# A change to a kernel

A Trainium2 kernel in raw Bass. Each change is traced through the code before it is run; then its result is given, and at the end why.

## The inputs

The reference program's inputs, by name, type and shape:

~~~text
x: float32 [4, 256, 256]
ctx_2048: float32 [4, 1601, 256]
mask_BxS2_bk0: bool [4, 1601]
L0_ffn_Wr: float32 [256, 8]
L0_ffn_Wg: float32 [8, 256, 256]
L0_ffn_Wu: float32 [8, 256, 256]
L0_ffn_Wd: float32 [8, 256, 256]
L1_xattn_W_qkv: float32 [768, 256]
L1_xattn_W_o: float32 [256, 256]
L1_xattn_beta_q: float32 []
L1_xattn_beta_k: float32 []
L1_xattn_gate: float32 []
L1_xattn_log_tau: float32 []
L1_ffn_w1: float32 [1024, 256]
L1_ffn_w2: float32 [256, 1024]
~~~

## The kernel

This version passes the check below. Parts that the changes do not touch are left out, as marked.

~~~python
from contextlib import ExitStack
import numpy as np
import concourse.bass as bass
from concourse import mybir
F32 = mybir.dt.float32
F32R = mybir.dt.float32r
BF16 = mybir.dt.bfloat16
U8 = mybir.dt.uint8
U32 = mybir.dt.uint32
ALU = mybir.AluOpType
ACT = mybir.ActivationFunctionType
AX = mybir.AxisListType
P = 128
B, S, D = 4, 256, 256
M = 1601
E = 8
F = 256
H4 = 1024
TOPK = 54
KC = D // P
NT = B * S // P
TB = S // P
EPS = 1e-5
SCALE = float(D) ** -0.5
# ... lines 25 to 31 stand in the diff
UNITS = [[m for m in range(4 * u, 4 * u + 4) if m < NMC] for u in range(-(-NMC // 4))]
NU = len(UNITS)
HALF = -(-M // 2)
# ... lines 35 to 43 stand in the diff
    s = [("pairs", t)]
    for i in range(len(h)):
        s.append(h[i])
# ... lines 47 to 53 stand in the diff
            if todo:
                step = todo.pop(0)
                s.append(step)
# ... lines 57 to 60 left out
        while ("cut", t) not in s:
            fill(1)
# ... lines 63 to 69 stand in the diff
            return [(t, c) for t in tiles for c in range(NKC)]
        return [(t, c) for c in range(NKC) for t in tiles]
# ... lines 72 to 77 stand in the diff
                s.extend([("max1", t), ("exp1", t)])
            if i % 2:
                fill(fills)
    def values(l, tiles, fills, between=()):
# ... lines 82 to 84 left out
        for n, unit in enumerate(units):
            s.append(("pvm", *unit))
            if n + 2 < len(units):
                s.extend([("pT", *units[n + 2]), ("pTe", *units[n + 2])])
            if n == 1:
                s.extend(between)
            if unit[2] == NU - 1:
# ... lines 92 to 104 stand in the diff
                fill(fills)
    def readout(t, fills, between=()):
        values(3, [t], fills, between)
        s.append(("wo", t))
        fill(5)
        s.append(("x3", t))
    def ffn(t):
        return [[("st4", t), ("rs4", t)], [("xq", t)], [("q4", t), ("q4e", t)],
                [("up", t, 0), ("gelu", t, 0), ("up", t, 1), ("gelu", t, 1)], [("gq", t)],
                [("h4T", t), ("h4e", t)], [("dn", t), ("fin", t)], [("store", t)]]
    def experts(b, tiles, extra, fills):
# ... lines 116 to 122 stand in the diff
            for chain, late in chains:
                if 0 <= e - late < E - 1:
                    s.extend(chain[e - late])
            s.extend(extra.get(e, []))
            busy = any(0 <= e - late < E and chain[e - late][0][0] in ("xq", "gq") for chain, late in chains)
            fill(0 if busy else fills)
        for i in range(TB):
            s.extend([("down", b, E - 1, i), ("upd", b, E - 1, i)])
        for chain, late in chains:
            for group in chain[E - late:] if late else chain[E - 1:]:
                s.extend(group)
# ... lines 134 to 140 stand in the diff
    s.append(("wrs",))
    values(1, (0, 1), 0, [("r1", 0)])
    s.extend(norm(2, 0))
# ... lines 144 to 190 left out
    for group in ffn(NT - 2):
        s.extend(group)
        fill(2)
    finish(NT - 1)
    readout(NT - 1, 1)
# ... lines 196 to 202 stand in the diff
    return {step: n + 1 for n, step in enumerate(step for step in STEPS if step[0] in ops)}
# ... lines 204 to 209 stand in the diff
for _step in STEPS:
    if _step[0] in ("router", "wqs", "down", "qT", "wo", "dn"):
# ... lines 212 to 215 left out
T_BY, S_BY, O_BY = list(T_USE), list(S_USE), list(O_USE)
PT_USE = {step[1:]: i for i, step in enumerate(step for step in STEPS if step[0] == "pT")}
# ... lines 218 to 245 stand in the diff
    return [load for _, _, load in sorted(loads)]
LOADS = build_loads()
def two_layers(nc, x, ctx, ctxT, mask, Wr, Wg, Wu, Wd, WqT, WoT, beta_q, beta_k, gate, log_tau, w1T, w2T, out):
    es = ExitStack()
    with es:
        def sb(name, shape, dt=F32):
# ... lines 252 to 273 stand in the diff
        wo_sb = sb("wo_sb", [P, KC, D])
        wr_raw = sb("wr_raw", [P, KC, E])
        wr_hi = sb("wr_hi", [P, KC, E], F32R)
        wr_lo = sb("wr_lo", [P, KC, E], F32R)
        w1q = sb("w1q", [P, KC, H4], BF16)
# ... lines 279 to 285 stand in the diff
        gel_q = sb("gel_q", [P, 2, H4], BF16)
        gelT = sb("gelT", [P, 2, H4], BF16)
        fin = sb("fin", [P, 2, D])
# ... lines 289 to 298 left out
        mv4 = sb("mv4", [P, 2, 2])
        var4 = sb("var4", [P, NT])
        rstd4 = sb("rstd4", [P, NT])
# ... lines 302 to 322 left out
        scal = sb("scal", [P, 12])
# ... lines 324 to 326 left out
        xmx = sb("xmx", [P, NT])
        xinv = sb("xinv", [P, NT])
        xscl = sb("xscl", [P, NT])
# ... lines 330 to 337 left out
        T_bank = [bank("T0"), bank("T1")]
# ... lines 339 to 347 stand in the diff
        consts, pool_link = sem("consts"), sem("pool_link")
        lo_done, rstd_done, rs4_done = (sem(k) for k in ("lo_done", "rstd_done", "rs4_done"))
        hi_done, mask_done, xTe_done, pTe_done, exp1_done = (
            sem(k) for k in ("hi_done", "mask_done", "xTe_done", "pTe_done", "exp1_done"))
        silu_done, egap_done, coef_e_done, qTe_done, s3e_done = (
            sem(k) for k in ("silu_done", "egap_done", "coef_e_done", "qTe_done", "s3e_done"))
        exp3_done, aTe_done, gelu_done = (sem(k) for k in ("exp3_done", "aTe_done", "gelu_done"))
        xT_done, s1_done, pT_done, pvm_done, router_done = (
            sem(k) for k in ("xT_done", "s1_done", "pT_done", "pvm_done", "router_done"))
        G_done, U_done, down_done, wqs_done, qT_done = (
# ... lines 358 to 364 stand in the diff
            sem(k) for k in ("rt1_done", "rt2_done", "rout_taken", "mul_done", "upd_done", "coef_done"))
        wrs_done, wqa_done, wqb_done, wsum_taken, thr_done, cut_done, topmax_done = (
            sem(k) for k in ("wrs_done", "wqa_done", "wqb_done", "wsum_taken", "thr_done", "cut_done", "topmax_done"))
        x3_done, st4_done, xq_done, q4e_done, gq_done, h4e_done, fin_done = (
            sem(k) for k in ("x3_done", "st4_done", "xq_done", "q4e_done", "gq_done", "h4e_done", "fin_done"))
        block = es.enter_context(nc.Block())
        mask = mask.bitcast(U8).rearrange("(b m) -> b m", b=B)
        def t_bank(step):
            return T_bank[T_USE[step] % 2]
        def s_bank(step):
# ... lines 375 to 380 stand in the diff
        w_ints = {1: w1q[:, :, :], 2: w2q[:, :, :].rearrange("p (a k) d -> p a (k d)", a=2)}
        def pT_read(eng, l, t, u):
            eng.wait_ge(pvm_done, n("pvm", l, t, u))
        def last_x_update(eng, l, b, t):
            if l == 1:
                eng.wait_ge(x_in[b], 16)
            elif l == 2:
                eng.wait_ge(x1_done, n("x1", t))
            elif l == 3:
                eng.wait_ge(upd_done, n("upd", b, E - 1, t % TB))
        @block.sync
        def _(sp):
            x_v = x.rearrange("(t p) d -> p t d", p=P)
            sp.dma_start(x_res[:, 0:2, :], x_v[:, 0:2, :]).then_inc(x_in[0], 16)
            for kind, *key in LOADS:
# ... lines 396 to 410 stand in the diff
                    if i >= NV:
                        sp.wait_ge(pvm_done, n(*last_use_v(*V_BY[i - NV])))
                    b = a if l == 1 else a // 2
                    r, k = MROWS[UNITS[g][-1]], len(UNITS[g])
# ... lines 415 to 429 stand in the diff
                    if i >= NWD:
                        sp.wait_ge(down_done, n("down", *G_BY[i - NWD], TB - 1))
                    sp.dma_start(wd_ring[:, i % NWD, :, :], Wd[e].rearrange("(k p) d -> p k d", p=P)) \
                      .then_inc(wd_in[i % NWD], 16)
        @block.gpsimd
        def _(pool):
# ... lines 436 to 447 left out
            pool.memset(cand_l[:, :, 0:1], -BELOW_ALL).then_inc(consts, 1)
            pool.memset(row3[:, :, M:RW], BELOW_ALL).then_inc(consts, 1)
            pool.wait_ge(consts, 6 + E)
            for step in STEPS:
# ... lines 452 to 457 left out
                elif op == "rs4":
                    pool.wait_ge(st4_done, n("st4", *key))
# ... lines 460 to 470 stand in the diff
            act.dma_start(wr_raw[:, :, :], Wr.rearrange("(k p) e -> p k e", p=P)).then_inc(wr_in, 16)
            act.dma_start(wq_sb[:, :, :], WqT.rearrange("(k p) d -> p k d", p=P)).then_inc(fixed_in, 16)
            act.dma_start(wo_sb[:, :, :], WoT.rearrange("(k p) d -> p k d", p=P)).then_inc(fixed_in, 16)
            for i, v in enumerate((beta_q, beta_k, gate, log_tau)):
                act.dma_start(scal[:, i:i + 1], v.partition_broadcast(P)).then_inc(small_in, 16)
            for step in STEPS:
                op, key = step[0], step[1:]
                if op == "mask":
                    b = key[0]
                    act.wait_ge(mask_in, 16 * (b + 1))
                    if b >= 2:
                        act.wait_ge(s1e_done, n("s1e", 2 * b - 3, NKC - 1))
                    act.activation(mask_add[:, b % 2, 0:M], mask_u8[:, :], ACT.Copy, scale=-NEG, bias=NEG) \
                       .then_inc(mask_done, 1)
                    if b + 1 < B:
                        act.wait_ge(mask_done, n("mask", b))
                        act.dma_start(mask_u8[:, :], mask[b + 1:b + 2, :].partition_broadcast(P)).then_inc(mask_in, 16)
                elif op == "xTe":
# ... lines 489 to 507 stand in the diff
                    act.wait_ge(max1_done, n("max1", t))
                    row = row1[:, t % 2, 0:M]
                    act.activation(row, row, ACT.Exp, bias=nm1[:, t:t + 1], scale=SCALE,
                                   accum_out=sum1[:, t:t + 1]).then_inc(exp1_done, 1)
                elif op == "pTe":
# ... lines 513 to 517 left out
                    r, w = MROWS[UNITS[u][-1]], len(UNITS[u]) * P
# ... lines 519 to 530 stand in the diff
                    act.wait_ge(G_done, n("G", b, e))
                    if i >= NHID:
                        act.wait_ge(down_done, n("down", *G_BY[i - NHID], TB - 1))
# ... lines 534 to 538 left out
                elif op == "coef_e":
                    act.wait_ge(small_in, 64)
                    act.activation(scal[:, 4:5], scal[:, 2:3], ACT.Exp, scale=-1.0).then_inc(coef_e_done, 1)
                    act.activation(scal[:, 5:6], scal[:, 3:4], ACT.Exp).then_inc(coef_e_done, 1)
# ... lines 543 to 553 left out
                elif op == "qTe":
                    b = key[0]
                    act.wait_ge(coef_done, 1)
# ... lines 557 to 574 stand in the diff
                    act.wait_ge(thr_done, n("thr", t))
                    act.activation(fold[:, t % 2, 0:M], row3[:, t % 4, 0:M], ACT.Exp, bias=nmax3[:, t:t + 1]) \
                       .then_inc(exp3_done, 1)
                elif op == "aTe":
# ... lines 579 to 582 left out
                    act.activation(aT[:, o, :], acc(3, t, o)[:, 0:P], ACT.Copy).then_inc(aTe_done, 1)
                elif op == "gelu":
# ... lines 585 to 588 left out
                    act.activation(gel[:, t % 2, 512 * h:512 * h + 512], s_bank(("up", t, h))[:, :], ACT.Gelu,
                                   scale=xdeq[:, t:t + 1]).then_inc(gelu_done, 1)
# ... lines 591 to 597 left out
        def _(pe):
            def product(dst, a, b, first, last):
                pe.matmul(dst, a[0], b[0], start=first, stop=False)
                pe.matmul(dst, a[0], b[1], start=False, stop=False)
                return pe.matmul(dst, a[1], b[0], start=False, stop=last)
            def t_free(step):
                i = T_USE[step]
# ... lines 605 to 612 stand in the diff
                    pe.wait_ge(pTe_done, n("pTe", *key))
# ... lines 614 to 628 left out
            def o_free(step):
# ... lines 630 to 640 left out
                    pe.wait_ge(wsum_taken, n("wqs", *key))
# ... lines 642 to 648 stand in the diff
                    pe.wait_ge(fin_done, n("fin", *key))
            pe.wait_ge(consts, 6 + E)
            for step in STEPS:
                op, key = step[0], step[1:]
                if op == "xT":
# ... lines 654 to 656 left out
                    for k in range(KC):
                        for i in range(TB):
                            mm = pe.transpose(t_bank(step)[:, (TB * k + i) * P:(TB * k + i + 1) * P],
                                              xn[:, XN_USE[key] % 2, i, k * P:(k + 1) * P], ident[:, :])
                    mm.then_inc(xT_done, 1)
# ... lines 662 to 680 stand in the diff
                    t_free(step)
                    if l == 1:
                        pe.wait_ge(exp1_done, n("exp1", t))
                        src = row1[:, t % 2, :]
# ... lines 685 to 687 left out
                    for a, m in enumerate(UNITS[u]):
                        r = MROWS[m]
                        mm = pe.transpose(t_bank(step)[0:r, a * P:(a + 1) * P], src[:, m * P:m * P + r], ident[:, :])
                    mm.then_inc(pT_done, 1)
                elif op == "pvm":
# ... lines 693 to 698 left out
                    pe.wait_ge(v_in[i % NV], 16 * (i // NV + 1))
                    pe.wait_ge(pTe_done, n("pTe", *key))
                    for a, m in enumerate(UNITS[u]):
                        r = MROWS[m]
                        if l == 1:
                            mm = pe.matmul(acc(1, t)[:, 0:D], pT[0:r, j, a, :], v_ring[0:r, i % NV, a, :],
                                           start=m == 0, stop=m == NMC - 1)
                        else:
                            for o in range(KC):
                                mm = pe.matmul(acc(3, t, o)[:, 0:P], v_ring[0:r, i % NV, a, o * P:(o + 1) * P],
                                               pT[0:r, j, a, :], start=m == 0, stop=m == NMC - 1)
                    mm.then_inc(pvm_done, 1)
# ... lines 711 to 729 stand in the diff
                        dst, k0 = G_bank, 0
                    else:
                        if i:
                            pe.wait_ge(mul_done, n("mul", *G_BY[i - 1]))
                        dst, k0 = U_bank, KC
                    for f in range(F // P):
# ... lines 736 to 743 stand in the diff
                    j = E * b + e
                    o_free(step)
                    pe.wait_ge(wd_in[j % NWD], 16 * (j // NWD + 1))
                    pe.wait_ge(mul_done, n("mul", b, e))
                    for f in range(F // P):
                        mm = pe.matmul(o_bank(step)[:, 0:D], hid[:, j % NHID, f, i * P:(i + 1) * P],
                                       wd_ring[:, j % NWD, f, :], start=f == 0, stop=f == F // P - 1)
                    mm.then_inc(down_done, 1)
# ... lines 752 to 756 left out
                elif op == "qT":
                    b = key[0]
                    o_free(step)
                    pe.wait_ge(xTe_done, n("xTe", 3, b))
                    pe.wait_ge(fixed_in, 32)
# ... lines 762 to 768 stand in the diff
                    o_free(step)
                    pe.wait_ge(aTe_done, n("aTe", t, KC - 1))
                    for k in range(KC):
                        mm = pe.matmul(o_bank(step)[:, 0:D], aT[:, k, :], wo_sb[:, k, :], start=k == 0, stop=k == KC - 1)
                    mm.then_inc(wo_done, 1)
                elif op == "q4":
                    t = key[0]
                    t_free(step)
                    pe.wait_ge(xq_done, n("xq", t))
                    tb = t_bank(step)[:, :].bitcast(BF16)
                    for k in range(KC):
                        mm = pe.transpose(tb[:, k * P:(k + 1) * P], xq[:, t % 2, k * P:(k + 1) * P], ident_b[:, :])
                    mm.then_inc(q4_done, 1)
                elif op == "up":
# ... lines 783 to 786 left out
                    for k in range(KC):
                        mm = pe.matmul(s_bank(step)[:, :], xqT[:, t % 2, k, :], w1q[:, k, 512 * h:512 * h + 512],
                                       start=k == 0, stop=k == KC - 1)
                    mm.then_inc(up_done, 1)
                elif op == "h4T":
# ... lines 792 to 795 left out
                    for k in range(H4 // P):
                        mm = pe.transpose(tb[:, k * P:(k + 1) * P], gel_q[:, t % 2, k * P:(k + 1) * P], ident_b[:, :])
                    mm.then_inc(h4T_done, 1)
                elif op == "dn":
# ... lines 800 to 802 left out
                    for k in range(H4 // P):
                        mm = pe.matmul(o_bank(step)[:, 0:D], gelT[:, t % 2, k * P:(k + 1) * P], w2q[:, k, :],
                                       start=k == 0, stop=k == H4 // P - 1)
                    mm.then_inc(dn_done, 1)
        @block.vector
        def _(dve):
            links = [0]
            def link(ins):
                links[0] += 1
                ins.then_inc(dve_link, 1)
                dve.wait_ge(dve_link, links[0])
            dve.wait_ge(consts, 6 + E)
            for step in STEPS:
                op, key = step[0], step[1:]
                if op == "stats":
# ... lines 818 to 826 left out
                    dve.tensor_scalar(var_eps[:, i, :], mv[:, i, :, 1], EPS, None, ALU.add).then_inc(stats_done, 1)
                elif op == "norm":
# ... lines 829 to 831 left out
                    if i >= 2:
                        dve.wait_ge(xT_done, n("xT", *XN_BY[i - 2]))
                    for j in range(TB):
                        last = dve.tensor_scalar(xn[:, i % 2, j, :], x_res[:, 2 * b + j, :], mv[:, i % 2, j, 0:1],
# ... lines 836 to 856 stand in the diff
                    t = key[0]
                    dve.wait_ge(s1e_done, n("s1e", t, NKC - 1))
                    link(dve.tensor_reduce(mx1[:, t:t + 1], mx1c[:, t % 2, :], AX.X, ALU.max))
                    dve.tensor_scalar(nm1[:, t:t + 1], mx1[:, t:t + 1], -SCALE, None, ALU.mult).then_inc(max1_done, 1)
                elif op == "r1":
# ... lines 862 to 864 left out
                    dve.scalar_tensor_tensor(out=r1[:, t:t + 2], in0=mx1[:, t:t + 2], scalar=NEG / 16,
                                             in1=r1[:, t:t + 2], op0=ALU.is_gt, op1=ALU.mult).then_inc(r1_done, 1)
                elif op == "x1":
# ... lines 868 to 871 left out
                    dve.scalar_tensor_tensor(out=x_res[:, t, :], in0=acc(1, t)[:, 0:D], scalar=r1[:, t:t + 1],
                                             in1=x_res[:, t, :], op0=ALU.mult, op1=ALU.add).then_inc(x1_done, 1)
# ... lines 874 to 879 left out
                elif op == "rt1":
                    b = key[0]
                    dve.wait_ge(router_done, n("router", b))
                    dve.tensor_copy(logits[:, :, :].rearrange("p t e -> p (t e)"),
                                    o_bank(("router", b))[:, 0:TB * E]).then_inc(rout_taken, 1)
# ... lines 885 to 888 left out
                    dve.tensor_tensor(gap[:, :], top8[:, :, 1], top8[:, :, 0], ALU.subtract).then_inc(rt1_done, 1)
# ... lines 890 to 983 left out
                elif op == "thr":
# ... lines 985 to 988 left out
                    dve.tensor_reduce(thr3[:, t:t + 1], split_min[:, :], AX.X, ALU.max).then_inc(thr_done, 1)
# ... lines 990 to 997 left out
                elif op == "x3":
# ... lines 999 to 1001 left out
                    dve.wait_ge(upd_done, n("upd", t // 2, E - 1, t % 2))
                    dve.scalar_tensor_tensor(out=x_res[:, t, :], in0=o_bank(("wo", t))[:, 0:D], scalar=r3[:, t:t + 1],
                                             in1=x_res[:, t, :], op0=ALU.mult, op1=ALU.add).then_inc(x3_done, 1)
                elif op == "st4":
                    t = key[0]
                    dve.wait_ge(x3_done, n("x3", t))
                    link(dve.bn_stats(bn4[:, t % 2, :], x_res[:, t, :]))
                    link(dve.bn_aggr(mv4[:, t % 2, :], bn4[:, t % 2, :]))
                    dve.tensor_scalar(var4[:, t:t + 1], mv4[:, t % 2, 1:2], EPS, None, ALU.add).then_inc(st4_done, 1)
                elif op == "xq":
# ... lines 1012 to 1027 stand in the diff
                    if t >= 2:
                        dve.wait_ge(up_done, n("up", t - 2, 1))
# ... lines 1030 to 1083 left out
~~~

## The check

Each version is built for the chip and then run in the instruction-level simulator with its race detector on. The run must end, and the outputs must be finite and agree with the reference within bounds. A version can fail by a data race, a semaphore race, a deadlock, NaN or inf, wrong values, a read of memory that it has not written, or a refusal by the build. The simulator fills memory that was never written with NaN and refuses most reads of bytes that still belong to an earlier tile.

## Change 1, to the kernel above

~~~diff
--- before.py
+++ after.py
@@ -25,7 +25,8 @@
 NEG = -1.6e31
 BELOW_ALL = -3.0e38
 MAGIC = 12582912.0
-KCHUNKS = [(0, 402), (402, 400), (802, 400), (1202, 399)]
+KCHUNKS = [(0, 402), (402, 400), (802, 400), (1201, 400)]
+AGAIN = [max(0, sum(KCHUNKS[i - 1]) - c) if i else 0 for i, (c, w) in enumerate(KCHUNKS)]
 NKC = len(KCHUNKS)
 NMC = -(-M // P)
 MROWS = [min(P, M - P * m) for m in range(NMC)]
@@ -35,9 +36,9 @@
 ROUNDS_H = -(-TOPK // 8)
 ROUNDS_L = -(-(TOPK // 2) // 8)
 RW = 2 * HALF
-NK, NV, NGS, NG, NWD = 5, 5, 2, 3, 3
+NV, NGS, NG, NWD = 5, 2, 5, 3
 NHID, NPT = 3, 3
-LA = 2
+LOOK = NG - 1
 def topk_passes(t):
     h = [(op, t, r) for r in range(ROUNDS_H) for op in ("maxH", "repH")][:-1]
     l = [(op, t, r) for r in range(ROUNDS_L) for op in ("maxL", "repL")][:-1]
@@ -47,7 +48,7 @@
         if i < len(l):
             s.append(l[i])
     return s + [("thr", t)]
-def build():
+def build(pieces):
     s, todo = [], []
     def fill(n):
         for _ in range(n):
@@ -63,7 +64,7 @@
     def norm(l, b):
         return [("stats", l, b), ("rstd", l, b), ("norm", l, b)]
     def columns(l, b):
-        return [("xT", l, b), ("xTe", l, b)] + ([("xTlo", b)] if l == 2 else [])
+        return [("xT", l, b), ("xTe", l, b)] + ([("xTlo", l, b)] if l < 3 else [])
     def scores(l, b, by_tile):
         tiles = (2 * b, 2 * b + 1)
         if by_tile:
@@ -72,6 +73,8 @@
     def scores1(b, fills, between, by_tile=True):
         for i, (t, c) in enumerate(scores(1, b, by_tile)):
             s.extend([("s1", t, c), ("s1e", t, c)])
+            if t % 2:
+                split_behind("k", 1, b, c)
             if i in between:
                 s.extend(between[i])
             if c == NKC - 1:
@@ -92,13 +95,18 @@
                 s.extend([("x1", unit[1])] if l == 1 else [("aTe", unit[1], o) for o in range(KC)])
             fill(fills)
     def split(n):
-        if n < B * E:
-            s.extend([("hi", n // E, n % E), ("lo", n // E, n % E)])
+        if n < len(pieces):
+            s.extend([("hi", n), ("lo", n)])
+    def split_behind(*piece):
+        if pieces:
+            split(pieces.index(piece) + LOOK)
     def queries(b):
-        s.extend([("qT", b), ("qTe", b)])
+        s.extend([("qT", b), ("qTe", b), ("qTlo", b)])
     def scores3(b, fills):
         for i, (t, c) in enumerate(scores(3, b, True)):
             s.extend([("s3", t, c), ("s3e", t, c)])
+            if t % 2:
+                split_behind("k", 3, b, c)
             if c == NKC - 1:
                 todo.extend(topk_passes(t))
             if i % 2:
@@ -116,7 +124,7 @@
         chains = [(ffn(t), i) for i, t in enumerate(tiles)]
         for e in range(E):
             s.extend([("G", b, e), ("silu", b, e), ("U", b, e), ("mul", b, e)])
-            split(E * b + e + LA)
+            split_behind("gu", b, e)
             if e:
                 for i in range(TB):
                     s.extend([("down", b, e - 1, i), ("upd", b, e - 1, i)])
@@ -134,7 +142,7 @@
     def router(b):
         return [("router", b), ("rt1", b), ("egap", b)]
     s.extend([("mask", 0)] + norm(1, 0) + columns(1, 0) + norm(1, 1))
-    for n in range(LA):
+    for n in range(LOOK):
         split(n)
     s.extend([("mask", 1)])
     scores1(0, 0, {3: columns(1, 1)}, by_tile=False)
@@ -196,7 +204,17 @@
     for group in ffn(NT - 1):
         s.extend(group)
     return s
-STEPS = build()
+def first_uses(steps):
+    found = {}
+    for step in steps:
+        if step[0] in ("s1", "s3"):
+            found.setdefault(("k", int(step[0][1]), step[1] // 2, step[2]))
+        elif step[0] == "G":
+            found.setdefault(("gu", step[1], step[2]))
+    return list(found)
+PIECES = first_uses(build([]))
+PIECE = {k: i for i, k in enumerate(PIECES)}
+STEPS = build(PIECES)
 AT = {step: i for i, step in enumerate(STEPS)}
 assert len(AT) == len(STEPS)
 def count(*ops):
@@ -204,6 +222,11 @@
 COUNT = {op: count(op) for op in {step[0] for step in STEPS}}
 def n(op, *key):
     return COUNT[op][(op, *key)]
+def n_of(step):
+    return COUNT[step[0]][step]
+ARRIVED = []
+for _i, _k in enumerate(PIECES):
+    ARRIVED.append((ARRIVED[_i - NGS] if _i >= NGS else 0) + (32 if _k[0] == "gu" else 16))
 T_USE = {step: i for i, step in enumerate(step for step in STEPS if step[0] in ("xT", "pT", "q4", "h4T"))}
 S_USE = {step: i for i, step in enumerate(step for step in STEPS if step[0] in ("s1", "s3", "up"))}
 O_USE = {}
@@ -218,28 +241,24 @@
 PT_BY = list(PT_USE)
 XN_BY = [step[1:] for step in STEPS if step[0] == "norm"]
 XN_USE = {k: i for i, k in enumerate(XN_BY)}
-XT_BY = [step[1:] for step in STEPS if step[0] == "xT" and step[1] != 2]
+XT_BY = [step[1:] for step in STEPS if step[0] == "xT" and step[1] != 3]
 XT_USE = {k: i for i, k in enumerate(XT_BY)}
-K_BY = [(int(step[0][1]), step[1] // 2, step[2]) for step in STEPS if step[0] in ("s1", "s3") and step[1] % 2 == 0]
 V_BY = [((1, step[2] // 2, step[3]) if step[1] == 1 else (3, step[2], step[3])) for step in STEPS
         if step[0] == "pvm" and (step[1] == 3 or step[2] % 2 == 0)]
 G_BY = [(b, e) for b in range(B) for e in range(E)]
-K_USE = {k: i for i, k in enumerate(K_BY)}
 V_USE = {k: i for i, k in enumerate(V_BY)}
-def last_use_k(l, b, c):
-    return ("s%d" % l, 2 * b + 1, c)
+def last_use(kind, *key):
+    return ("s%d" % key[0], 2 * key[1] + 1, key[2]) if kind == "k" else ("U", *key)
 def last_use_v(l, a, g):
     return ("pvm", l, 2 * a + 1 if l == 1 else a, g)
 def build_loads():
     loads = []
-    for i, k in enumerate(K_BY):
-        free = AT[last_use_k(*K_BY[i - NK])] if i >= NK else -1
-        loads.append((free, AT[("s%d" % k[0], 2 * k[1], k[2])], ("k", *k)))
+    for i, k in enumerate(PIECES):
+        loads.append((AT[("lo", i - NGS)] if i >= NGS else -1, AT[("hi", i)], k))
     for i, k in enumerate(V_BY):
         free = AT[last_use_v(*V_BY[i - NV])] if i >= NV else -1
         loads.append((free, AT[("pvm", k[0], 2 * k[1] if k[0] == 1 else k[1], k[2])], ("v", *k)))
     for i, k in enumerate(G_BY):
-        loads.append((AT[("lo", *G_BY[i - NGS])] if i >= NGS else -1, AT[("hi", *k)], ("gu", *k)))
         loads.append((AT[("down", *G_BY[i - NWD], 1)] if i >= NWD else -1, AT[("down", *k, 0)], ("wd", *k)))
     for b in range(1, B):
         loads.append((-1, AT[("stats", 1, b)], ("x", b)))
@@ -252,22 +271,22 @@
             return es.enter_context(nc.sbuf_tensor(name, shape, dt))
         def sem(name):
             return es.enter_context(nc.semaphore(name))
-        k_ring = sb("k_ring", [P, NK, KC, 402])
         v_ring = sb("v_ring", [P, NV, 4, D])
-        gu_stage = sb("gu_stage", [P, NGS, 2 * KC, F])
-        gu_hi = sb("gu_hi", [P, NG, 2 * KC, F], F32R)
-        gu_lo = sb("gu_lo", [P, NG, 2 * KC, F], F32R)
+        stage = sb("stage", [P, NGS, 2 * KC * F])
+        ring_hi = sb("ring_hi", [P, NG, 2 * KC * F], F32R)
+        ring_lo = sb("ring_lo", [P, NG, 2 * KC * F], F32R)
         wd_ring = sb("wd_ring", [P, NWD, KC, D])
         row3 = sb("row3", [P, 4, RW])
         row1 = sb("row1", [P, 2, RW])
         fold = sb("fold", [P, 2, RW])
         x_res = sb("x_res", [P, NT, D])
         xn = sb("xn", [P, 2, TB, D])
-        xT = sb("xT", [P, 2, KC, S])
-        xT_hi = sb("xT_hi", [P, KC, S], F32R)
-        xT_lo = sb("xT_lo", [P, KC, S], F32R)
+        xT = sb("xT", [P, KC, S])
+        xT_hi = sb("xT_hi", [P, 2, KC, S], F32R)
+        xT_lo = sb("xT_lo", [P, 2, KC, S], F32R)
         pT = sb("pT", [P, NPT, 4, P])
-        qT = sb("qT", [P, KC, S])
+        qT_hi = sb("qT_hi", [P, KC, S], F32R)
+        qT_lo = sb("qT_lo", [P, KC, S], F32R)
         aT = sb("aT", [P, KC, P])
         hid = sb("hid", [P, NHID, 2, S])
         wq_sb = sb("wq_sb", [P, KC, D])
@@ -279,7 +298,7 @@
         w2q = sb("w2q", [P, H4 // P, D], BF16)
         mask_u8 = sb("mask_u8", [P, M], U8)
         mask_add = sb("mask_add", [P, 2, RW], BF16)
-        xn4 = sb("xn4", [P, 2, D])
+        xn4 = sb("xn4", [P, D])
         xq = sb("xq", [P, 2, D], BF16)
         xqT = sb("xqT", [P, 2, KC, P], BF16)
         gel = sb("gel", [P, 2, H4])
@@ -339,9 +358,8 @@
         O_bank = [bank("O0"), bank("O1")]
         G_bank, U_bank = bank("G"), bank("U")
         x_in = [sem(f"x_in{b}") for b in range(B)]
-        k_in = [sem(f"k_in{i}") for i in range(NK)]
         v_in = [sem(f"v_in{i}") for i in range(NV)]
-        gu_in = [sem(f"gu_in{i}") for i in range(NGS)]
+        piece_in = [sem(f"piece_in{i}") for i in range(NGS)]
         wd_in = [sem(f"wd_in{i}") for i in range(NWD)]
         fixed_in, wr_in, small_in, mask_in, w_in = (sem(k) for k in ("fixed_in", "wr_in", "small_in", "mask_in", "w_in"))
         stored = [sem("stored0"), sem("stored1")]
@@ -358,7 +376,7 @@
             sem(k) for k in ("G_done", "U_done", "down_done", "wqs_done", "qT_done"))
         s3_done, wo_done, q4_done, up_done, h4T_done, dn_done = (
             sem(k) for k in ("s3_done", "wo_done", "q4_done", "up_done", "h4T_done", "dn_done"))
-        dve_link = sem("dve_link")
+        dve_link, qTlo_done = sem("dve_link"), sem("qTlo_done")
         stats_done, norm_done, xTlo_done, s1e_done, max1_done, r1_done, x1_done = (
             sem(k) for k in ("stats_done", "norm_done", "xTlo_done", "s1e_done", "max1_done", "r1_done", "x1_done"))
         rt1_done, rt2_done, rout_taken, mul_done, upd_done, coef_done = (
@@ -375,6 +393,22 @@
             return S_bank[S_USE[step] % 2]
         def o_bank(step):
             return O_bank[O_USE[step] % 2]
+        def piece(buf, n):
+            key = PIECES[n]
+            if key[0] == "gu":
+                return buf.rearrange("p (k f) -> p k f", f=F)
+            w = KCHUNKS[key[3]][1]
+            return buf[:, 0:KC * w].rearrange("p (k m) -> p k m", m=w)
+        def parts(n):
+            return piece(ring_hi[:, n % NG, :], n), piece(ring_lo[:, n % NG, :], n)
+        def piece_used(eng, n):
+            step = last_use(*PIECES[n])
+            eng.wait_ge({"s1": s1_done, "s3": s3_done, "U": U_done}[step[0]], n_of(step))
+        def columns_used(eng, l, b):
+            if l == 1:
+                eng.wait_ge(s1_done, n("s1", 2 * b + 1, NKC - 1))
+            else:
+                eng.wait_ge(U_done, n("U", b, E - 1))
         def acc(l, t, o=0):
             return o_bank(("acc", l, t, o))
         w_raw = row3[:, 2:4, 0:H4]
@@ -396,15 +430,21 @@
                 if kind == "x":
                     b = key[0]
                     sp.dma_start(x_res[:, 2 * b:2 * b + 2, :], x_v[:, 2 * b:2 * b + 2, :]).then_inc(x_in[b], 16)
-                elif kind == "k":
-                    l, b, c = key
-                    i = K_USE[(l, b, c)]
-                    if i >= NK:
-                        free = last_use_k(*K_BY[i - NK])
-                        sp.wait_ge(s1_done if free[0] == "s1" else s3_done, n(*free))
-                    c0, w = KCHUNKS[c]
-                    sp.dma_start(k_ring[:, i % NK, :, 0:w], ctxT[b, :, c0:c0 + w].rearrange("(k p) m -> p k m", p=P)) \
-                      .then_inc(k_in[i % NK], 16)
+                elif kind in ("k", "gu"):
+                    i = PIECE[(kind, *key)]
+                    if i >= NGS:
+                        sp.wait_ge(lo_done, n("lo", i - NGS))
+                    dst = piece(stage[:, i % NGS, :], i)
+                    if kind == "k":
+                        c0, w = KCHUNKS[key[2]]
+                        sp.dma_start(dst, ctxT[key[1], :, c0:c0 + w].rearrange("(k p) m -> p k m", p=P)) \
+                          .then_inc(piece_in[i % NGS], 16)
+                    else:
+                        e = key[1]
+                        sp.dma_start(dst[:, 0:KC, :], Wg[e].rearrange("(k p) f -> p k f", p=P)) \
+                          .then_inc(piece_in[i % NGS], 16)
+                        sp.dma_start(dst[:, KC:, :], Wu[e].rearrange("(k p) f -> p k f", p=P)) \
+                          .then_inc(piece_in[i % NGS], 16)
                 elif kind == "v":
                     l, a, g = key
                     i = V_USE[(l, a, g)]
@@ -415,15 +455,6 @@
                     m0 = P * UNITS[g][0]
                     sp.dma_start(v_ring[0:r, i % NV, 0:k, :],
                                  ctx[b, m0:m0 + k * r, :].rearrange("(k p) d -> p k d", p=r)).then_inc(v_in[i % NV], 16)
-                elif kind == "gu":
-                    b, e = key
-                    i = E * b + e
-                    if i >= NGS:
-                        sp.wait_ge(lo_done, n("lo", *G_BY[i - NGS]))
-                    sp.dma_start(gu_stage[:, i % NGS, 0:KC, :], Wg[e].rearrange("(k p) f -> p k f", p=P)) \
-                      .then_inc(gu_in[i % NGS], 16)
-                    sp.dma_start(gu_stage[:, i % NGS, KC:, :], Wu[e].rearrange("(k p) f -> p k f", p=P)) \
-                      .then_inc(gu_in[i % NGS], 16)
                 else:
                     b, e = key
                     i = E * b + e
@@ -460,11 +491,11 @@
                     t = key[0]
                     pool.tensor_tensor(rstd4[:, t:t + 1], var4[:, t:t + 1], minus_half[:, 0:1], ALU.pow).then_inc(rs4_done, 1)
                 elif op == "lo":
-                    b, e = key
-                    i = E * b + e
-                    pool.wait_ge(hi_done, n("hi", b, e))
-                    pool.tensor_tensor(gu_lo[:, i % NG, :, :], gu_stage[:, i % NGS, :, :],
-                                       gu_hi[:, i % NG, :, :].bitcast(F32), ALU.subtract).then_inc(lo_done, 1)
+                    i = key[0]
+                    pool.wait_ge(hi_done, n("hi", i))
+                    hi, lo = parts(i)
+                    pool.tensor_tensor(lo, piece(stage[:, i % NGS, :], i), hi.bitcast(F32), ALU.subtract) \
+                        .then_inc(lo_done, 1)
         @block.scalar
         def _(act):
             act.dma_start(mask_u8[:, :], mask[0:1, :].partition_broadcast(P)).then_inc(mask_in, 16)
@@ -489,19 +520,15 @@
                     l, b = key
                     act.wait_ge(xT_done, n("xT", l, b))
                     src = t_bank(("xT", l, b))[:, :]
-                    if l == 2:
+                    if l == 3:
                         if b:
-                            act.wait_ge(U_done, n("U", b - 1, E - 1))
-                        dst = xT_hi[:, :, :]
+                            act.wait_ge(qT_done, n("qT", b - 1))
+                        dst = xT[:, :, :]
                     else:
                         i = XT_USE[key]
                         if i >= 2:
-                            pl, pb = XT_BY[i - 2]
-                            if pl == 1:
-                                act.wait_ge(s1_done, n("s1", 2 * pb + 1, NKC - 1))
-                            else:
-                                act.wait_ge(qT_done, n("qT", pb))
-                        dst = xT[:, i % 2, :, :]
+                            columns_used(act, *XT_BY[i - 2])
+                        dst = xT_hi[:, i % 2, :, :]
                     act.activation(dst.rearrange("p k s -> p (k s)"), src, ACT.Copy).then_inc(xTe_done, 1)
                 elif op == "exp1":
                     t = key[0]
@@ -519,12 +546,11 @@
                     act.activation(pT[0:r, i % NPT, :, :].rearrange("p a s -> p (a s)")[:, 0:w],
                                    t_bank(("pT", *key))[0:r, 0:w], ACT.Copy).then_inc(pTe_done, 1)
                 elif op == "hi":
-                    b, e = key
-                    i = E * b + e
-                    act.wait_ge(gu_in[i % NGS], 32 * (i // NGS + 1))
+                    i = key[0]
+                    act.wait_ge(piece_in[i % NGS], ARRIVED[i])
                     if i >= NG:
-                        act.wait_ge(U_done, n("U", *G_BY[i - NG]))
-                    act.activation(gu_hi[:, i % NG, :, :], gu_stage[:, i % NGS, :, :], ACT.Copy).then_inc(hi_done, 1)
+                        piece_used(act, i - NG)
+                    act.activation(parts(i)[0], piece(stage[:, i % NGS, :], i), ACT.Copy).then_inc(hi_done, 1)
                 elif op == "silu":
                     b, e = key
                     i = E * b + e
@@ -557,18 +583,19 @@
                     act.wait_ge(qT_done, n("qT", b))
                     if b:
                         act.wait_ge(s3_done, n("s3", 2 * b - 1, NKC - 1))
-                    act.activation(qT[:, :, :].rearrange("p k s -> p (k s)"), o_bank(("qT", b))[:, :], ACT.Copy,
+                    act.activation(qT_hi[:, :, :].rearrange("p k s -> p (k s)"), o_bank(("qT", b))[:, :], ACT.Copy,
                                    scale=scal[:, 11:12]).then_inc(qTe_done, 1)
                 elif op == "s3e":
                     t, c = key
                     c0, w = KCHUNKS[c]
+                    a = AGAIN[c]
                     act.wait_ge(s3_done, n("s3", t, c))
                     if c == 0:
                         if t >= 4:
                             act.wait_ge(pT_done, n("pT", 3, t - 4, NU - 1))
                         elif t >= 2:
                             act.wait_ge(wqb_done, 2)
-                    act.activation(row3[:, t % 4, c0:c0 + w], s_bank(("s3", t, c))[:, 0:w], ACT.Copy) \
+                    act.activation(row3[:, t % 4, c0 + a:c0 + w], s_bank(("s3", t, c))[:, a:w], ACT.Copy) \
                        .then_inc(s3e_done, 1)
                 elif op == "exp3":
                     t = key[0]
@@ -605,8 +632,8 @@
                 if i < 2:
                     return
                 op, *key = T_BY[i - 2]
-                if op == "xT" and key[0] == 2:
-                    pe.wait_ge(xTlo_done, n("xTlo", key[1]))
+                if op == "xT" and key[0] < 3:
+                    pe.wait_ge(xTlo_done, n("xTlo", *key))
                 elif op == "xT":
                     pe.wait_ge(xTe_done, n("xTe", *key))
                 elif op == "pT":
@@ -642,7 +669,7 @@
                 elif op == "down":
                     pe.wait_ge(upd_done, n("upd", *key))
                 elif op == "qT":
-                    pe.wait_ge(qTe_done, n("qTe", *key))
+                    pe.wait_ge(qTlo_done, n("qTlo", *key))
                 elif op == "wo":
                     pe.wait_ge(x3_done, n("x3", *key))
                 else:
@@ -662,19 +689,22 @@
                 elif op in ("s1", "s3"):
                     t, c = key
                     b, l = t // 2, int(op[1])
-                    i = K_USE[(l, b, c)]
+                    i = PIECE[("k", l, b, c)]
                     w = KCHUNKS[c][1]
                     s_free(step)
-                    pe.wait_ge(k_in[i % NK], 16 * (i // NK + 1))
+                    pe.wait_ge(lo_done, n("lo", i))
                     if l == 1:
-                        pe.wait_ge(xTe_done, n("xTe", 1, b))
-                        lhs = xT[:, XT_USE[(1, b)] % 2, :, :]
+                        pe.wait_ge(xTlo_done, n("xTlo", 1, b))
+                        j = XT_USE[(1, b)] % 2
+                        lhs = xT_hi[:, j, :, :], xT_lo[:, j, :, :]
                     else:
-                        pe.wait_ge(qTe_done, n("qTe", b))
-                        lhs = qT[:, :, :]
+                        pe.wait_ge(qTlo_done, n("qTlo", b))
+                        lhs = qT_hi[:, :, :], qT_lo[:, :, :]
+                    hi, lo = parts(i)
+                    cols = slice((t % 2) * P, (t % 2 + 1) * P)
                     for k in range(KC):
-                        mm = pe.matmul(s_bank(step)[:, 0:w], lhs[:, k, (t % 2) * P:(t % 2 + 1) * P],
-                                       k_ring[:, i % NK, k, 0:w], start=k == 0, stop=k == KC - 1)
+                        mm = product(s_bank(step)[:, 0:w], (lhs[0][:, k, cols], lhs[1][:, k, cols]),
+                                     (hi[:, k, :], lo[:, k, :]), k == 0, k == KC - 1)
                     mm.then_inc(s1_done if l == 1 else s3_done, 1)
                 elif op == "pT":
                     l, t, u = key
@@ -711,19 +741,22 @@
                 elif op == "router":
                     b = key[0]
                     o_free(step)
-                    pe.wait_ge(xTe_done, n("xTe", 2, b))
-                    pe.wait_ge(xTlo_done, n("xTlo", b))
+                    pe.wait_ge(xTlo_done, n("xTlo", 2, b))
                     pe.wait_ge(wrs_done, 2)
+                    j = XT_USE[(2, b)] % 2
                     for i in range(TB):
                         cols = slice(i * P, (i + 1) * P)
                         for k in range(KC):
-                            mm = product(o_bank(step)[:, i * E:(i + 1) * E], (xT_hi[:, k, cols], xT_lo[:, k, cols]),
+                            mm = product(o_bank(step)[:, i * E:(i + 1) * E], (xT_hi[:, j, k, cols], xT_lo[:, j, k, cols]),
                                          (wr_hi[:, k, :], wr_lo[:, k, :]), k == 0, k == KC - 1)
                     mm.then_inc(router_done, 1)
                 elif op in ("G", "U"):
                     b, e = key
                     i = E * b + e
-                    pe.wait_ge(lo_done, n("lo", b, e))
+                    g = PIECE[("gu", b, e)]
+                    pe.wait_ge(lo_done, n("lo", g))
+                    hi, lo = parts(g)
+                    j = XT_USE[(2, b)] % 2
                     if op == "G":
                         if i:
                             pe.wait_ge(silu_done, n("silu", *G_BY[i - 1]))
@@ -736,8 +769,8 @@
                         for k in range(KC):
                             cols = slice(f * P, (f + 1) * P)
                             mm = product(dst[:, f * S:(f + 1) * S],
-                                         (gu_hi[:, i % NG, k0 + k, cols], gu_lo[:, i % NG, k0 + k, cols]),
-                                         (xT_hi[:, k, :], xT_lo[:, k, :]), k == 0, k == KC - 1)
+                                         (hi[:, k0 + k, cols], lo[:, k0 + k, cols]),
+                                         (xT_hi[:, j, k, :], xT_lo[:, j, k, :]), k == 0, k == KC - 1)
                     mm.then_inc(G_done if op == "G" else U_done, 1)
                 elif op == "down":
                     b, e, i = key
@@ -762,7 +795,7 @@
                     for j in range(KC):
                         for k in range(KC):
                             mm = pe.matmul(o_bank(step)[:, j * S:(j + 1) * S], wq_sb[:, k, j * P:(j + 1) * P],
-                                           xT[:, XT_USE[(3, b)] % 2, k, :], start=k == 0, stop=k == KC - 1)
+                                           xT[:, k, :], start=k == 0, stop=k == KC - 1)
                     mm.then_inc(qT_done, 1)
                 elif op == "wo":
                     t = key[0]
@@ -836,21 +869,30 @@
                                                  rstd[:, i % 2, j:j + 1], ALU.subtract, ALU.mult)
                     last.then_inc(norm_done, 1)
                 elif op == "xTlo":
+                    l, b = key
+                    j = XT_USE[key] % 2
+                    dve.wait_ge(xTe_done, n("xTe", l, b))
+                    dve.tensor_tensor(xT_lo[:, j, :, :].rearrange("p k s -> p (k s)"), t_bank(("xT", l, b))[:, :],
+                                      xT_hi[:, j, :, :].rearrange("p k s -> p (k s)").bitcast(F32), ALU.subtract) \
+                       .then_inc(xTlo_done, 1)
+                elif op == "qTlo":
                     b = key[0]
-                    dve.wait_ge(xTe_done, n("xTe", 2, b))
-                    dve.tensor_tensor(xT_lo[:, :, :].rearrange("p k s -> p (k s)"), t_bank(("xT", 2, b))[:, :],
-                                      xT_hi[:, :, :].rearrange("p k s -> p (k s)").bitcast(F32), ALU.subtract) \
-                       .then_inc(xTlo_done, 1)
+                    dve.wait_ge(qTe_done, n("qTe", b))
+                    dve.scalar_tensor_tensor(out=qT_lo[:, :, :].rearrange("p k s -> p (k s)"), in0=o_bank(("qT", b))[:, :],
+                                             scalar=scal[:, 11:12],
+                                             in1=qT_hi[:, :, :].rearrange("p k s -> p (k s)").bitcast(F32),
+                                             op0=ALU.mult, op1=ALU.subtract).then_inc(qTlo_done, 1)
                 elif op == "s1e":
                     t, c = key
                     c0, w = KCHUNKS[c]
+                    a = AGAIN[c]
                     dve.wait_ge(s1_done, n("s1", t, c))
                     if c == 0:
                         dve.wait_ge(mask_done, n("mask", t // 2))
                         if t >= 2:
                             dve.wait_ge(pT_done, n("pT", 1, t - 2, NU - 1))
-                    dve.tensor_tensor_reduce(out=row1[:, t % 2, c0:c0 + w], in0=s_bank(("s1", t, c))[:, 0:w],
-                                             in1=mask_add[:, (t // 2) % 2, c0:c0 + w], scale=1.0, scalar=BELOW_ALL,
+                    dve.tensor_tensor_reduce(out=row1[:, t % 2, c0 + a:c0 + w], in0=s_bank(("s1", t, c))[:, a:w],
+                                             in1=mask_add[:, (t // 2) % 2, c0 + a:c0 + w], scale=1.0, scalar=BELOW_ALL,
                                              op0=ALU.add, op1=ALU.max, accum_out=mx1c[:, t % 2, c:c + 1]) \
                        .then_inc(s1e_done, 1)
                 elif op == "max1":
@@ -1012,16 +1054,16 @@
                     t = key[0]
                     c = slice(t, t + 1)
                     dve.wait_ge(rs4_done, n("rs4", t))
-                    link(dve.tensor_scalar(xn4[:, t % 2, :], x_res[:, t, :], mv4[:, t % 2, 0:1], rstd4[:, t:t + 1], ALU.subtract, ALU.mult))
-                    link(dve.tensor_reduce(xmx[:, c], xn4[:, t % 2, :], AX.X, ALU.max, apply_absolute_value=True))
+                    link(dve.tensor_scalar(xn4[:, :], x_res[:, t, :], mv4[:, t % 2, 0:1], rstd4[:, t:t + 1], ALU.subtract, ALU.mult))
+                    link(dve.tensor_reduce(xmx[:, c], xn4[:, :], AX.X, ALU.max, apply_absolute_value=True))
                     link(dve.tensor_scalar(xmx[:, c], xmx[:, c], EPS, None, ALU.max))
                     link(dve.reciprocal(xinv[:, c], xmx[:, c]))
                     link(dve.tensor_scalar(xscl[:, c], xinv[:, c], 127.0, None, ALU.mult))
                     dve.tensor_scalar(xdeq[:, c], xmx[:, c], wdeq[:, 0:1], 1.0 / 127.0, ALU.mult, ALU.mult)
-                    link(dve.tensor_scalar(xn4[:, t % 2, :], xn4[:, t % 2, :], xscl[:, c], MAGIC, ALU.mult, ALU.add))
+                    link(dve.tensor_scalar(xn4[:, :], xn4[:, :], xscl[:, c], MAGIC, ALU.mult, ALU.add))
                     if t >= 2:
                         dve.wait_ge(q4_done, n("q4", t - 2))
-                    dve.tensor_scalar(xq[:, t % 2, :], xn4[:, t % 2, :], MAGIC, -128.0, ALU.subtract, ALU.max).then_inc(xq_done, 1)
+                    dve.tensor_scalar(xq[:, t % 2, :], xn4[:, :], MAGIC, -128.0, ALU.subtract, ALU.max).then_inc(xq_done, 1)
                 elif op == "q4e":
                     t = key[0]
                     dve.wait_ge(q4_done, n("q4", t))
~~~

### Trace

1. The diff in order.
 - Constants: the last of KCHUNKS becomes (1201, 400), and AGAIN is new. NK goes, NG becomes 5, LOOK = 4.
 - build(pieces): xTlo for l = 1 and 2, split_behind after the odd-tile s1/s3 and after mul, qTlo added.
 - PIECES, PIECE and ARRIVED are new. XT_BY now holds l = 1 and 2. K_BY is dropped. build_loads goes over PIECES.
 - Buffers: k_ring, gu_stage, gu_hi and gu_lo become stage, ring_hi and ring_lo. xT is single. xT_hi and xT_lo are double. qT is split. xn4 is single.
 - Semaphores: piece_in and qTlo_done are new; k_in and gu_in go.
 - Engines: SP loads, Pool lo, Act xTe/hi/qTe/s3e, PE waits and products, DVE xTlo/qTlo/s1e/xq.

2. AGAIN. For i = 3, sum((802, 400)) = 1202, and 1202 - 1201 = 1. For i = 1, 402 - 402 = 0, and for i = 2, 802 - 802 = 0. So AGAIN = [0, 0, 0, 1]. In s1e the output is row1[1202:1601], the input is bank columns 1:400 (399 wide), and the mask is 1202:1601. Lengths agree. Column 1201 comes only from chunk 2, so no write is duplicated. The even width of 400 suits F32R operands. M = 1601 ends exactly at 1201 + 400, so the ctxT read stays inside.

3. Space per partition, in bytes.
 - Old: k_ring 5*2*402*4 = 16080; gu_stage 2*1024*4 = 8192; gu_hi and gu_lo 3*4096*2 = 24576; xT 4096; xT_hi and xT_lo 2048 each; qT 2048; xn4 2048. The total is 61136.
 - New: stage 2*4096 = 8192; ring_hi and ring_lo 5*4096*2 = 40960; xT 2048; xT_hi and xT_lo 4096 each; qT_hi and qT_lo 4096; xn4 1024. The total is 64512.
 - Growth is 3376 bytes. The full total cannot be formed, because lines 289 to 298, 302 to 322 and others are left out. The Trainium skill's SBUF page gives about 208 KiB usable. The xn4 halving suggests a tight fit but proves nothing.
 - A k piece takes 2*402 = 804 floats of the 1024 in a slot, so it fits.

4. PIECES order. In build([]), split does nothing since 0 < 0 is false, and split_behind is guarded by `if pieces`. first_uses lists keys in order of first use; G stands for gu. There are 4*4*2 = 32 k pieces and 32 gu pieces, 64 in all. Does each get exactly one hi/lo? Four come from the prologue, and the rest from split_behind(piece) at index + 4. Each piece triggers once: for k, at the odd tile with chunk c; for gu, at the expert. So hi covers 4..63, and `AT` uniqueness holds.

5. Does the trigger order match the index order? With scores by_tile, tile 2b runs c = 0..3, then tile 2b+1 runs c = 0..3, and the triggers fall at the odd tile. First uses fall at the even tile. By_tile False interleaves: s1(0,0), s1(1,0), and so on. If other pieces are first used between the even tile's scores and the odd tile's, trigger order could differ from PIECES order. In the printed builders, scores1 and scores3 run all chunks of a batch in one loop; `between` adds columns, and fill adds top-k steps from todo. No G step stands inside the printed parts. The callers at lines 144 to 190 are left out, so an `extra` or `between` holding scores could only be there; the printed code does not show it.

6. Is a piece split before its first use? Take by_tile for batch b with k pieces i..i+3. s(2b, 0..3) needs lo(i..i+3) before any trigger of this batch. They were issued by triggers of pieces i-4..i-1, all of which are used earlier. At the start, 0..3 come from the prologue; then trigger i gives i+4. For batch 1's k pieces 4..7, triggers 0..3 stand in batch 0. Within gu, expert e's trigger gives four ahead. The hi of i+4 needs ring slot (i+4) % 5, whose earlier holder is i-1. This is `piece_used(act, i - NG)`, and i-1's last use lies before trigger i. So no cycle arises on Act: hi(i+4) waits for last_use(i-1), placed earlier in STEPS.

7. Stage ring, NGS = 2. The SP load of piece i waits for lo(i-2). hi(i) waits ARRIVED[i] on piece_in[i % 2]. ARRIVED accumulates 16 for k and 32 for gu: pieces 0, 2, 4 give 16, 32, 48, and piece i's increments come only after lo(i-2), which follows hi(i-2)'s wait. So a value is met only by its own increments. Piece_in increments on one slot are serialised by that lo wait. In the loads sort, (free, need, load) has free = AT[lo(i-2)] increasing and need = AT[hi(i)] increasing, so pieces stay in index order. A load with free = -1 goes first, ordered by need. Does an early SP wait block something? Each wait is for a step at `free`; steps before it need loads whose own free is smaller than their need, and a load needed before AT[free] also has free' < need' < free, so it sorts earlier. The sort key keeps that property for every kind, so no deadlock is seen. Two gu and k keys never tie at one need.

8. PE transpose bank reuse. t_free for xT with l < 3 waits xTlo(*key), where key is a list (l, b), so n("xTlo", l, b) is right. xTlo reads the bank after xTe. For l = 3 it waits xTe. Act and DVE do not read the bank together, since xTlo waits xTe_done.

9. xT_hi slots. XT_BY holds l = 1 and 2, and use i waits columns_used(XT_BY[i-2]): s1 of tile 2b+1 last chunk, or U(b, E-1). For l = 2 the readers on PE are router(b) and the G/U products. U of the last expert follows the router on PE, because PE matmuls complete in program order as the skill's TensorE page states. Does s1(2b+1, NKC-1) finish last? In both orders tile 2b+1 chunk 3 is last. xTlo writes xT_lo[j] after xTe, which waited for the readers, so DVE is covered by that chain. Cyclic risk: the use of XT i needs the last reader of i-2 to lie earlier in STEPS.

10. Could that wait point forwards in STEPS? Opening: columns(1,0), then columns(1,1) at between[3] of batch 0. The next, i = 2, would be (1,2), (2,0) or similar. Earlier, xT_hi (l = 2) was single, and ring xT held l = 1 and 3 with its own wait. With ring [(1,0), (1,1), (2,0), ...], (2,0) waits s1(1,3), which lies earlier. Then columns (1,2) waits s1(3,3), or with (1,2) after (2,0) a wait on batch 1's scores. Later (2,1) may wait U(0,7) or s1(5,3), and (1,3) may wait U of a previous batch. The order stands in lines 144 to 190, left out. If two l = 1 columns came while experts of batch b still ran, an Act wait could stand before a needed U. The printed lines do not decide this.

11. xT for l = 3 is single. xTe(3,b) waits qT(b-1), which is the only reader. It closes.

12. qT. qTe writes qT_hi after s3(2b-1, 3), then qTlo on DVE waits qTe and reads o_bank. o_free for qT now waits qTlo. scal[:, 11:12] is written under coef_done, waited by Act's qTe before qTe_done, so DVE sees it by the chain. qT_lo's old readers are the same s3 products, covered through qTe. T/S/O use tables: O_USE lists "qT" among users, with the condition unchanged.

13. Operand legality. product takes F32R hi and lo on both sides. Act writes F32R into ring_hi. lo on Pool reads stage and ring_hi and writes ring_lo, all SBUF. DVE scalar_tensor_tensor has one PSUM tensor in0, one SBUF in1 and a [P,1] SBUF scalar, which is legal. Score output is w = 402 or 400 fp32, below 512. The product flags are start on k == 0 for the first matmul and stop on the last. Pieces read `hi[:, k, :]` with width w, the bank's 0:w. `ring_hi[:, n % NG, :]` gives a 2-D AP for rearrange with f = 256, so k = 4.

14. Readers of a slot. G and U of expert e share g and wait lo(g). U is last on PE. hi rewriting waits U or the odd-tile score. lo(i) writes ring_lo after hi_done(i), so it inherits that wait. ring_lo is read only by PE. v waits and pvm are unchanged.

15. xn4 single. All uses are DVE: write, reduce and rescale are linked. The final tensor_scalar of tile t reads xn4 and writes xq, with then_inc(xq_done), unlinked. The next xq of tile t+1 writes xn4. Is that final read ordered before the new write? That is a same-engine WAR, and the new write comes first after `wait_ge(rs4_done, n("rs4", t+1))`. rs4(t+1) waits st4(t+1), a DVE op. When st4(t+1) is issued after xq(t) on DVE, its bn_stats and bn_aggr are linked and wait; in-order completion then covers xq(t). In ffn chains of two tiles with late 0 and 1, group order for e = 1 is chain 0's xq, then chain 1's st4, rs4; xq(t+1) comes at e = 2. So links intervene, and Vector is strict FIFO.

16. s3e starts at row3 c0 + a = 1202 from bank column 1, 399 long. The skill's element alignment rule is kept. s1e accum over 399 columns gives the right max.

17. Weighing. Accuracy: hi/lo products drop only lo*lo, so top-k thresholds from s3 stay near fp32 but not equal, and the router already uses this form. Semaphore count: -5 k_in, -2 gu_in, +2 piece_in, +1 qTlo_done, so it falls. The riskiest new access is the ring_hi rewrite by hi(i), closed by `piece_used(act, i - NG)`. The open points are the left-out step order in step 10 and the space total. The forecast is a pass.

Verdict before the run: it passes the check (chance of passing: 70 in 100).

### Result

The version passed the check.

## Why change 1 passed

A near version failed with a data race:

~~~text
RaceCondition: Single-core race (core 0)
WRITE(row1) without proper synchronization with prior op WRITE(row1) which is DVE instruction #54, but this WRITE is only synchronized with DVE instructions through #53.
Prior Instruction I-4477 : DVE TENSOR_TENSOR_REDUCE_ADD_MAX wait:S[s1_done]>=11 out=[dt.float32@row1_set+802:[[3204, 128], [1, 400]], dt.float32@mx1c_set+2:[[8, 128], [1, 1]]] in=[dt.float32@S0_set:[[512, 128], [1, 400]], dt.bfloat16@mask_add_set+2404:[[3204, 128], [1, 400]], -300000000000000000000000000000000000000, 1] isa_opcode=174 verify=True op_name=TENSOR_TENSOR_REDUCE_ADD_MAX rd1_en=True subdim=0 shape=CustomDveShape.TTSS imm2=0.0 row=1 perf_max=0 stateful=False 
[cut]
~~~

From that version to this one:

~~~diff
--- before.py
+++ after.py
@@ -27,4 +27,5 @@
 MAGIC = 12582912.0
 KCHUNKS = [(0, 402), (402, 400), (802, 400), (1201, 400)]
+AGAIN = [max(0, sum(KCHUNKS[i - 1]) - c) if i else 0 for i, (c, w) in enumerate(KCHUNKS)]
 NKC = len(KCHUNKS)
 NMC = -(-M // P)
@@ -588,4 +589,5 @@
                     t, c = key
                     c0, w = KCHUNKS[c]
+                    a = AGAIN[c]
                     act.wait_ge(s3_done, n("s3", t, c))
                     if c == 0:
@@ -594,5 +596,5 @@
                         elif t >= 2:
                             act.wait_ge(wqb_done, 2)
-                    act.activation(row3[:, t % 4, c0:c0 + w], s_bank(("s3", t, c))[:, 0:w], ACT.Copy) \
+                    act.activation(row3[:, t % 4, c0 + a:c0 + w], s_bank(("s3", t, c))[:, a:w], ACT.Copy) \
                        .then_inc(s3e_done, 1)
                 elif op == "exp3":
@@ -884,4 +886,5 @@
                     t, c = key
                     c0, w = KCHUNKS[c]
+                    a = AGAIN[c]
                     dve.wait_ge(s1_done, n("s1", t, c))
                     if c == 0:
@@ -889,6 +892,6 @@
                         if t >= 2:
                             dve.wait_ge(pT_done, n("pT", 1, t - 2, NU - 1))
-                    dve.tensor_tensor_reduce(out=row1[:, t % 2, c0:c0 + w], in0=s_bank(("s1", t, c))[:, 0:w],
-                                             in1=mask_add[:, (t // 2) % 2, c0:c0 + w], scale=1.0, scalar=BELOW_ALL,
+                    dve.tensor_tensor_reduce(out=row1[:, t % 2, c0 + a:c0 + w], in0=s_bank(("s1", t, c))[:, a:w],
+                                             in1=mask_add[:, (t // 2) % 2, c0 + a:c0 + w], scale=1.0, scalar=BELOW_ALL,
                                              op0=ALU.add, op1=ALU.max, accum_out=mx1c[:, t % 2, c:c + 1]) \
                        .then_inc(s1e_done, 1)
~~~

The rule comes from the message: a later write to the same bytes must be ordered behind the earlier one, even when both are on DVE. The last chunk now starts at 1201, while `(802, 400)` ends at column 1201, so both chunks score that column.

In the near version `s1e` wrote `c0:c0 + w` for each chunk, so chunks 2 and 3 both wrote `row1` column 1201. The message shows the prior write at `row1_set+802`, 400 wide (802 to 1201), with `s1_done` >= 11. Eight scores of batch 0 plus three make this tile 2, chunk 2. The new write is ordered only through DVE #53, and the prior write is #54. Likely the next write is tile 2, chunk 3: its wait on `s1_done` reaches only the bank's user two scores back, tile 2, chunk 1. The lines of `s_free` are left out. In batch 0, `by_tile=False` puts the same tile's previous chunk two scores back, which fits the report starting in batch 1.

`AGAIN` is [0, 0, 0, 1], so `row1[:, t % 2, c0 + a:c0 + w]` starts at 1202, with the bank read from 1 and the mask from 1202. No column is written twice. On a chip the double write is not run; both writes carry the same column's score, so harm looks unlikely.

The trace in hindsight. The forecast was right. Step 2 decided it: it computes `AGAIN` as [0, 0, 0, 1] and finds that column 1201 comes only from chunk 2. It does not say that a second write would be unordered on DVE; step 16 checks only the start, the width, the alignment and the maximum.

The byte sums recount to 61136 and 64512, growth 3376, and the pieces to 32 + 32 = 64.

Step 3 left the full space total open and step 10 left the order of the callers open, both on left-out lines. Step 5 rested on them too. The pass settles these: the kernel fits, no deadlock appears, and the split order serves every first use in this schedule. The remark in step 2 that an even width suits F32R is a guess.

To carry over. When neighbouring chunks are made to overlap so that a width changes, check every store of the chunk results for a column written twice, and whether a wait orders the two writes even on one engine. A bank-reuse wait may cover only the chunk before the previous one.
